# A change to a kernel

A Trainium2 kernel in raw Bass. Each change is traced through the code before it is run; then its result is given, and at the end why.

## The inputs

The reference program's inputs, by name, type and shape:

~~~text
L0_attn_x: float32 [2, 1024, 128]
L0_attn_time_maa_x: float32 [128]
L0_attn_time_maa: float32 [4, 1, 1, 128]
L0_attn_maa_w1: float32 [128, 128]
L0_attn_maa_w2: float32 [4, 32, 128]
L0_attn_decay_w1: float32 [64, 128]
L0_attn_decay_w2: float32 [64, 128]
L0_attn_aaa_w1: float32 [16, 128]
L0_attn_aaa_w2: float32 [16, 128]
L0_attn_kkk_w1: float32 [16, 128]
L0_attn_kkk_w2: float32 [16, 128]
L0_attn_gate_w1: float32 [128, 128]
L0_attn_gate_w2: float32 [128, 128]
L0_attn_ma_w1: float32 [16, 128]
L0_attn_ma_w2: float32 [16, 128]
L0_attn_mk_w1: float32 [16, 128]
L0_attn_mk_w2: float32 [16, 128]
L0_attn_time_decay: float32 [128]
L0_attn_time_faaaa: float32 [128]
L0_attn_time_aaaaa: float32 [128]
L0_attn_time_misc_a: float32 [128]
L0_attn_time_misc_k: float32 [128]
L0_attn_Wr: float32 [128, 128]
L0_attn_Wk: float32 [128, 128]
L0_attn_Wv: float32 [128, 128]
L0_attn_Wo: float32 [128, 128]
L0_attn_ln_w: float32 [128]
L0_attn_ln_b: float32 [128]
L0_ffn_Wqkv: float32 [6, 128, 3072]
L0_ffn_q_scale: float32 [6, 64]
L0_ffn_k_scale: float32 [6, 64]
L0_ffn_Wo: float32 [6, 1024, 128]
L0_ffn_ln_g: float32 [6, 128]
L0_ffn_ln_b: float32 [6, 128]
L0_ffn_W1: float32 [6, 128, 682]
L0_ffn_b1: float32 [6, 682]
L0_ffn_W2: float32 [6, 341, 128]
L0_ffn_b2: float32 [6, 128]
~~~

## The kernel

This version passes the check below. Parts that the changes do not touch are left out, as marked.

~~~python
from collections import namedtuple
from contextlib import ExitStack
import numpy as np
import concourse.bass as bass
from concourse import mybir
from concourse.bass import ds
F32 = mybir.dt.float32
BF16 = mybir.dt.bfloat16
ALU = mybir.AluOpType
ACT = mybir.ActivationFunctionType
AX = mybir.AxisListType.X
P = 128
B, T, C = 2, 1024, 128
# ... lines 14 to 17 left out
CHUNK = 32
CHUNKS = N // CHUNK
SEQ_CHUNKS = T // CHUNK
Y_EPS, NORM_FLOOR, LN_EPS = 0.00064, 1e-12, 1e-5
DEPTH, DH, WINDOW = 6, 64, 32
AH = 16
INNER = AH * DH
PAIRS = AH // 2
FF = int(C * 4 * 2 / 3)
FF_PARTS = [(at, min(P, FF - at)) for at in range(0, FF, P)]
# ... lines 28 to 33 left out
class Signal:
    def __init__(self, signals, name, per=1, credit=0):
        self.sem, self.per, self.credit = signals.semaphore(name), per, credit
    def after(self, turn, part=None):
        return (turn + self.credit) * self.per + (self.per if part is None else part)
# ... lines 39 to 46 left out
        sem = self.semaphore(name)
# ... lines 48 to 70 left out
def build_projections(nc, a, t, loads, banks, v_dram, v_rep, xx, mix):
    with PhaseSignals(nc) as sems, ExitStack() as ctx:
# ... lines 73 to 113 left out
        place = {what: i for i, what in enumerate(order)}
# ... lines 115 to 143 left out
        def _(pe):
            pe.wait_ge(loaded_first.sem, 16 * len(FIRST_LOADS))
            for i, (name, j) in enumerate(order):
# ... lines 147 to 226 left out
        def _(act):
# ... lines 228 to 239 left out
            for name, j in order:
# ... lines 241 to 253 left out
                outs, made = reads[name]
# ... lines 255 to 260 left out
                for out, (r0, r1), func, column in outs:
                    bias = 0.0 if column is None else vecs[r0:r1, column:column + 1]
                    nc.scalar.activation(out[r0:r1, cols(out, j)], bank(name, j)[r0:r1, :], func, bias=bias).then_inc(made.sem, 1)
def build_steps(nc, a, sems, ctx, t, banks, v_dram, v_rep, state, y, zy, x_mid, x):
# ... lines 265 to 317 left out
    U_BANKS, Y_BANKS, S_BANKS = (banks[0], banks[1]), (banks[2], banks[3]), (banks[4], banks[5])
# ... lines 319 to 321 left out
    O_BANKS = CHAIN_BANKS
    PART_BANKS, CENTRE_BANKS, VAR_BANKS = (banks[7], banks[4], banks[0], banks[5]), (banks[2], banks[0]), (banks[3], banks[7])
# ... lines 324 to 328 left out
    def place(j):
        return ORDER.index(j)
# ... lines 331 to 485 left out
    def vector(dve):
# ... lines 487 to 631 left out
        def add_x(j):
# ... lines 633 to 639 left out
            for i, n in enumerate(range(PER * j, PER * (j + 1))):
# ... lines 641 to 743 left out
    def tensor(pe):
# ... lines 745 to 796 left out
        def last_y(i):
# ... lines 798 to 801 left out
            mm = nc.tensor.matmul(Y_BANKS[(CHUNK - 1) % 2][:, 0:2 * CHUNKS], t["collect"][:, P * i:P * (i + 1)],
                                  m2[:, (CHUNK - 1) % 2, i, :, :].rearrange("p s c -> p (s c)"), start=(i == 0), stop=(i == HS - 1))
            if i == HS - 1:
                mm.then_inc(y_product.sem, 1)
        def quads(out, left, right, cols):
            for q in range(P // QUAD):
                part = slice(QUAD * q, QUAD * (q + 1))
                mm = nc.tensor.matmul(out[part, cols], left[part], right[part], start=True, stop=True, skip_group_check=True)
            return mm
# ... lines 811 to 822 left out
        def part_of_starts(c0, c1):
            for n in range(c0, c1):
                for s in range(B):
# ... lines 826 to 833 left out
                    mm = quads(PART_BANKS[j], spread[:, SEQ_CHUNKS * s + n, :], zy[:, s, CHUNK * n:CHUNK * (n + 1)], slice(at, at + CHUNK))
                    if n % (SEQ_CHUNKS // 2) == SEQ_CHUNKS // 2 - 1:
                        mm.then_inc(y_part.sem, 1)
# ... lines 837 to 848 left out
        def project(j):
# ... lines 850 to 854 left out
            for i, n in enumerate(range(PER * j, PER * (j + 1))):
                mm = nc.tensor.matmul(O_BANKS[place(j) % 2][:, C * i:C * (i + 1)], yc[:, P * n:P * (n + 1)], t["w_o"][:, :], start=True, stop=True)
            mm.then_inc(o_product.sem, 1)
        def turn_x(j):
# ... lines 859 to 861 left out
            for i, n in enumerate(range(PER * j, PER * (j + 1))):
# ... lines 863 to 901 left out
PAIR = 2
BLOCK_PAIRS = BLOCKS // PAIR
PT = PAIR * P
RING = WINDOW + PAIR * P
V_SLOTS = 4
QUARTERS = PAIRS // 2
LAYER_PARTS = (("wqkv", 0, 512), ("wqkv", 512, 1024), ("wqkv", 1024, 1536), ("wqkv", 1536, 2048), ("wqkv", 2048, 2560), ("wqkv", 2560, 3072),
               ("qk_gain", 0, 4 * DH), ("wo", 0, 512), ("wo", 512, 1024), ("w1", 0, 2 * FF), ("w2", 0, len(FF_PARTS) * C))
LOAD_TURNS = 8
LAYER_WIDTHS = (("wqkv", 3 * INNER), ("wo", INNER), ("w1", 2 * FF), ("w2", len(FF_PARTS) * C), ("qk_gain", 4 * DH))
def build_stream(nc, a, sems, ctx, banks, x, x_mid, early, mixed, out):
# ... lines 913 to 916 left out
    def two(name, shape):
        return [sb(f"{name}{u}", shape) for u in range(2)]
    ident, masks_f, spread_f, norm_gb, eps, b1, b2, tables, spread16, mask16, centring, mean_ones, floor, minus_floor = (
        early[n] for n in ("ident", "mask_f", "spread_f", "norm_gb", "eps", "b1", "b2", "tables", "spread16", "mask16", "centring", "mean_ones",
                           "floor", "minus_floor"))
    xf = sb("xf", (P, N))
    wqkv, wo, w1, w2, qk_gain = ((early[name], sb(f"{name}_1", (P, width))) for name, width in LAYER_WIDTHS)
    gains, v_tok = two("gains", (P, 4, DH)), [sb(f"v_tok{u}", (P, INNER)) for u in range(V_SLOTS)]
    squares = sb("squares", (P, 2 * INNER))
    rot = sb("rot", (P, 3, 2 * INNER))
    turned, qk, rnorm = rot[:, 1, :], (rot[:, 0, :], rot[:, 2, :]), two("rnorm", (P, 2 * AH))
    q_T, k_T = sb("q_T", (P, PAIRS, P)), sb("k_T", (P, PAIRS, RING))
    v_shift = two("v_shift", (P, INNER))
    probs, p_T = two("probs", (P, PAIRS, 2, DH)), two("p_T", (P, 2, AH, WINDOW))
    p_blocks = sb("p_blocks", (P, 2, AH, WINDOW))
    last_blocks = squares[:, 0:INNER].rearrange("p (g h k) -> p g h k", g=2, k=WINDOW)
    o_T = sb("o_T", (P, PAIRS, PT))
    peak, total = two("peak", (P, 2, PAIRS)), two("total", (P, AH))
    xm = sb("xm", (P, B, T + 1))
    cent_sq, rstd, xn, xn_T = (sb(n, (P, PT)) for n in ("cent_sq", "rstd", "xn", "xn_T"))
    gate_T, ff_T = sb("gate_T", (P, len(FF_PARTS), PT)), sb("ff_T", (P, len(FF_PARTS), PT))
    CONSTS = 9
    const_loaded, masks_made = sig("const_loaded", credit=0), sig("masks_made", credit=0)
    LAYER_LOADS = len(LAYER_PARTS)
    w_loaded = sig("w_loaded", per=16 * LAYER_LOADS, credit=0)
    cleared = sig("cleared", credit=0)
    CLEARED = 2
    cleared_early = sig("cleared_early", credit=0)
    CLEARED_EARLY = 3
    x_ready = sig("x_ready", per=2, credit=BLOCK_PAIRS)
    gains_made = sig("gains_made")
    qk_product, v_product, squared = sig("qk_product", per=4), sig("st_v_product", per=2), sig("squared", per=4)
    rotated, rot_added, ss_made, above_floor = sig("rotated", per=4), sig("rot_added", per=2), sig("ss_made", per=2), sig("above_floor")
    rnorm_log, rnorm_made, qk_made, v_read = sig("rnorm_log"), sig("rnorm_made"), sig("qk_made", per=2), sig("v_read", per=2)
    v_placed, p_placed = sig("v_placed", per=2 * 16), sig("p_placed", per=2 * WINDOWS * 16)
    last_placed = sig("last_placed", per=2 * WINDOWS * 16, credit=0)
    q_turned, qT_made, k_turned, kT_made, halo_made = sig("q_turned", per=2), sig("qT_made", per=2), sig("k_turned", per=2), sig("kT_made", per=2), sig("halo_made")
    s_product, peak_made, shifted, exp_made = sig("s_product"), sig("peak_made", per=2), sig("shifted", per=2), sig("exp_made")
    total_made, p_normed, p_turned = sig("total_made", per=2), sig("p_normed"), sig("p_turned")
    o_product, oT_made = sig("st_o_product", credit=V_SLOTS), sig("oT_made", per=2)
    y_product, xm_made, cent_product = sig("st_y_product"), sig("xm_made", per=2), sig("cent_product")
    cent_squared, var_product, var_log, rstd_made = sig("cent_squared"), sig("st_var_product"), sig("var_log"), sig("rstd_made")
    x_normed, xnT_made = sig("x_normed"), sig("xnT_made")
    gate_product, gate_made, a_product = sig("up_gate_product", per=2), sig("gate_made", per=3), sig("up_a_product", per=2)
    ff_made, y2_product = sig("ff_made", per=3), sig("y2_product")
    Q_BANKS, K_BANKS, V_BANKS, FF_BANK = (banks[1], banks[2]), (banks[0], banks[1]), (banks[2], banks[0]), banks[3]
    QK_BANKS = Q_BANKS + K_BANKS
    S_BANKS, T_BANKS = (banks[4], banks[5]), (banks[6], banks[7])
    LAST = STREAM - 1
    LAST_PAIR = LAST // PAIR
    LAST_S_BANKS, BESIDE_FF_BANK, FINAL_BANKS = (banks[0], banks[1]), banks[2], S_BANKS
    FINAL_PARTS = ((0, 4), (4, 8), (8, 12), (12, 14), (14, 16))
    final_stats, final_mv = sb("fi_stats", (P, BLOCKS, 6)), sb("fi_mv", (P, BLOCKS, 2))
    f_turned, f_added, f_counted, f_gathered, f_log, f_inverted, f_normed, f_stored = (
        sig(n, credit=0) for n in ("fi_turned", "fi_added", "fi_counted", "fi_gathered", "fi_log", "fi_inverted", "fi_normed", "fi_stored"))
    def s_banks(n):
        return LAST_S_BANKS if n == LAST else S_BANKS
    def o_banks(n):
# ... lines 975 to 980 stand in the diff
        return ap.rearrange("p (h d) -> p h d", d=DH)
    def shifted_tokens(buf, n, count):
        s, t0 = (n % BLOCKS) // SEQ_BLOCKS, P * (n % SEQ_BLOCKS)
        return buf[:, s, t0:t0 + count]
    def halves(buf, m):
        s, t0 = (PAIR * m % BLOCKS) // SEQ_BLOCKS, P * (PAIR * m % SEQ_BLOCKS)
        return [(slice(0, 64), buf[0:64, s, t0:t0 + PT]), (slice(64, P), buf[64:P, s, t0 + 1:t0 + 1 + PT])]
    def ring_at(n):
        return WINDOW + P * (n % 2)
    def stream(turn):
        for n in range(STREAM):
            def at(lag, stage, *which):
                if 0 <= n - lag < STREAM:
                    stage(n - lag, *which)
            def pair(lag, stage, *which):
                if 0 <= n - lag < STREAM and (n - lag) % PAIR == PAIR - 1:
                    stage((n - lag) // PAIR, *which)
            turn(at, pair)
    def load_part(sp, layer, name, c0, c1):
        tile = {"wqkv": wqkv, "wo": wo, "w1": w1, "w2": w2, "qk_gain": qk_gain}[name][layer % 2]
        if name == "qk_gain":
            sp.dma_start(tile[:, :], a[name][ds(layer, 1), :].to_broadcast([P, c1])).then_inc(w_loaded.sem, 16)
        else:
            sp.dma_start(tile[:, c0:c1], a[name][ds(layer, 1), :, c0:c1].rearrange("l p n -> p (l n)")).then_inc(w_loaded.sem, 16)
    def place_last(queue, first, end):
        queue.wait_ge(p_turned.sem, p_turned.after(LAST))
        queue.wait_ge(o_product.sem, o_product.after(LAST - 2))
        for w in range(first, end):
            for half in range(2):
                row = DH * (w // 2) + WINDOW * half
                queue.dma_start(p_T[LAST % 2][row:row + WINDOW, w % 2, :, :],
                                last_blocks[WINDOW * w:WINDOW * (w + 1), half, :, :]).then_inc(last_placed.sem, 16)
    def load_early(sp):
        for tile, name in ((ident, "ident"), (masks_f, "mask"), (spread_f, "mask_spread"), (norm_gb, "norm_gb"), (eps, "eps"), (b1, "b1"), (b2, "b2")):
            sp.dma_start(tile[:, :], a[name]).then_inc(const_loaded.sem, 16)
        for h in range(2):
            part = slice(SEQ_BLOCKS // 2 * h, SEQ_BLOCKS // 2 * (h + 1))
            sp.dma_start(tables[:, part, :], a["tables"][:, part, :]).then_inc(const_loaded.sem, 16)
        for part in LAYER_PARTS:
            load_part(sp, 0, *part)
    def sync(sp):
        def place_v(n):
            u, tok, last = n % 2, v_tok[n % V_SLOTS], v_tok[(n - 1) % V_SLOTS]
            sp.wait_ge(v_read.sem, v_read.after(n))
            sp.wait_ge(o_product.sem, o_product.after(n - 2))
            sp.wait_ge(v_placed.sem, v_placed.after(n - 1))
            sp.dma_start(v_shift[u][WINDOW:P, :], tok[0:P - WINDOW, :]).then_inc(v_placed.sem, 16)
            sp.dma_start(v_shift[u][0:WINDOW, :], last[P - WINDOW:P, :]).then_inc(v_placed.sem, 16)
        def place_p(n):
            sp.wait_ge(p_turned.sem, p_turned.after(n))
            sp.wait_ge(o_product.sem, o_product.after(n - 2))
            sp.wait_ge(p_placed.sem, p_placed.after(n - 1))
            for w in range(WINDOWS):
                for half in range(2):
                    row = DH * (w // 2) + WINDOW * half
                    sp.dma_start(p_T[n % 2][row:row + WINDOW, w % 2, :, :], p_blocks[WINDOW * w:WINDOW * (w + 1), half, :, :]).then_inc(p_placed.sem, 16)
        def place(n):
            if n >= LAG_P:
                place_p(n - LAG_P)
            place_v(n)
# ... lines 1041 to 1045 left out
        for layer in range(DEPTH - 1):
            for n in range(BLOCKS):
# ... lines 1048 to 1051 left out
                for i, part in enumerate(LAYER_PARTS):
# ... lines 1053 to 1067 left out
    def gpsimd(pool):
# ... lines 1069 to 1076 left out
        def table_gains(n):
            pool.wait_ge(w_loaded.sem, w_loaded.after(n // BLOCKS))
            pool.wait_ge(rotated.sem, rotated.after(n - 2))
            nc.gpsimd.tensor_tensor(out=gains[n % 2][:, :, :].rearrange("p f d -> p (f d)"),
                                    in0=tables[:, ds(n % SEQ_BLOCKS, 1), :].rearrange("p n c -> p (n c)"),
                                    in1=layer_cols(qk_gain, n, 4 * DH), op=ALU.mult).then_inc(gains_made.sem, 1)
# ... lines 1083 to 1123 left out
    def tensor(pe):
        for s in (qk_product, v_product, q_turned, k_turned, s_product, o_product, y_product, cent_product,
                  var_product, gate_product, a_product, y2_product):
# ... lines 1127 to 1130 left out
        def project_qk(n, i):
            if i == 0:
                pe.wait_ge(x_ready.sem, x_ready.after(n // PAIR - BLOCK_PAIRS))
# ... lines 1134 to 1141 left out
            nc.tensor.matmul(QK_BANKS[i][:, :], shifted_tokens(x, n, P), layer_cols(wqkv, n, 3 * INNER, 512 * i, 512),
                             start=True, stop=True).then_inc(qk_product.sem, 1)
        def project_v(n, i):
            pe.wait_ge(rotated.sem, rotated.after(n, 2 + i))
            nc.tensor.matmul(V_BANKS[i][:, :], shifted_tokens(x, n, P), layer_cols(wqkv, n, 3 * INNER, 2 * INNER + 512 * i, 512),
                             start=True, stop=True).then_inc(v_product.sem, 1)
        def transposes(outs, turned, source, read, n):
            for i in range(PAIRS):
                if i % 4 == 0:
                    pe.wait_ge(read.sem, read.after(n, i // 4 + 1))
                mm = nc.tensor.transpose(outs[i // 4][:, P * (i % 4):P * (i % 4 + 1)], source[:, P * i:P * (i + 1)], ident[:, :])
                if i % 4 == 3:
                    mm.then_inc(turned.sem, 1)
        def turn_q(n):
# ... lines 1156 to 1159 left out
            else:
                transposes(S_BANKS, q_turned, qk[n % 2][:, 0:INNER], oT_made, n - 2)
        def turn_k(n):
            pe.wait_ge(qk_made.sem, qk_made.after(n, 2))
            transposes(T_BANKS, k_turned, qk[n % 2][:, INNER:2 * INNER], kT_made, n - 1)
# ... lines 1165 to 1170 left out
                                 mask[rows].to_broadcast([DH, PAIRS, 2 * WINDOW]), start=True, stop=False, skip_group_check=True)
        def scores(n, q):
            if q == 0:
                pe.wait_ge(kT_made.sem, kT_made.after(n))
                pe.wait_ge(halo_made.sem, halo_made.after(n // 2))
            for a_ in (2 * q, 2 * q + 1):
                for w in range(WINDOWS):
                    for p in range(2):
                        at, rows = WINDOW * w, slice(DH * p, DH * (p + 1))
                        keys = ring_at(n) - WINDOW + at
                        mm = nc.tensor.matmul(s_banks(n)[p][at:at + WINDOW, 2 * WINDOW * a_:2 * WINDOW * (a_ + 1)],
                                              q_T[rows, a_, at:at + WINDOW], k_T[rows, a_, keys:keys + 2 * WINDOW],
                                              start=False, stop=True, skip_group_check=True)
            if q == QUARTERS - 1:
                mm.then_inc(s_product.sem, 1)
        def outputs(n, q):
            if q == 0:
                if n < LAST - 1:
                    pe.wait_ge(shifted.sem, shifted.after(n + 1))
                elif n == LAST - 1:
                    pe.wait_ge(kT_made.sem, kT_made.after(LAST))
                else:
                    pe.wait_ge(shifted.sem, shifted.after(n))
                pe.wait_ge(v_read.sem, v_read.after(n))
                pe.wait_ge(v_placed.sem, v_placed.after(n))
                if n == LAST:
                    pe.wait_ge(last_placed.sem, last_placed.after(0))
                else:
                    pe.wait_ge(p_placed.sem, p_placed.after(n))
            for a_ in (2 * q, 2 * q + 1):
                for turn_ in range(2):
                    v = v_tok[n % V_SLOTS] if turn_ else v_shift[n % 2]
                    for g in range(2):
                        for p in range(2):
                            rows, head = slice(DH * g, DH * (g + 1)), 2 * a_ + p
                            at = DH * a_ + WINDOW * turn_
                            mm = nc.tensor.matmul(o_banks(n)[g][DH * p:DH * (p + 1), at:at + WINDOW], v[rows, DH * head:DH * (head + 1)],
                                                  p_T[n % 2][rows, turn_, head, :], start=True, stop=True, skip_group_check=True)
            if q == QUARTERS - 1:
                mm.then_inc(o_product.sem, 1)
        def project_o(m, h):
            n = PAIR * m
            if h == 0:
                pe.wait_ge(oT_made.sem, oT_made.after(n + 1))
                if m == LAST_PAIR - 1:
                    pe.wait_ge(v_read.sem, v_read.after(LAST))
                elif m == LAST_PAIR:
                    pe.wait_ge(x_ready.sem, x_ready.after(m - 2))
                else:
                    pe.wait_ge(x_ready.sem, x_ready.after(m - 1))
            for i in range(PAIRS // 2 * h, PAIRS // 2 * (h + 1)):
                mm = nc.tensor.matmul(ff_bank(m)[:, 0:PT], layer_cols(wo, n, INNER, C * i, C), o_T[:, i, :],
                                      start=(i == 0), stop=(i == PAIRS - 1))
            if h == 1:
                mm.then_inc(y_product.sem, 1)
        def centres(m):
            pe.wait_ge(xm_made.sem, xm_made.after(m))
            nc.tensor.matmul(ff_bank(m)[:, 0:PT], centring[:, :], shifted_tokens(xm, PAIR * m, PT), start=True, stop=True).then_inc(cent_product.sem, 1)
# ... lines 1229 to 1252 stand in the diff
                w = layer_cols(w2, PAIR * m, len(FF_PARTS) * C, C * i, C)
                mm = nc.tensor.matmul(ff_bank(m)[:, 0:PT], w[0:size], ff_T[0:size, i, :], start=(i == 0), stop=(i == len(FF_PARTS) - 1))
            mm.then_inc(y2_product.sem, 1)
        def turn(at, pair):
            at(2, turn_k)
            at(1, project_v, 1)
            pair(6, up_gate_tail)
            at(2, turn_q)
            at(0, project_qk, 0)
            pair(6, up_a_full)
            pair(5, variances)
            at(0, project_qk, 1)
            pair(6, up_a_tail)
            at(2, masks)
            at(2, scores, 0)
            at(2, scores, 1)
            at(2, scores, 2)
            at(2, scores, 3)
            at(0, project_qk, 2)
            pair(6, down)
            at(0, project_qk, 3)
            pair(5, up_gate_full)
            at(0, project_v, 0)
            pair(4, project_o, 0)
            pair(4, project_o, 1)
            at(3, outputs, 0)
            at(3, outputs, 1)
            at(3, outputs, 2)
            at(3, outputs, 3)
            pair(4, centres)
# ... lines 1283 to 1289 stand in the diff
            for n in range(n0, n1):
                mm = nc.tensor.transpose(FINAL_BANKS[part % 2][:, C * (n - n0):C * (n - n0 + 1)], xf[:, P * n:P * (n + 1)], ident[:, :])
            mm.then_inc(f_turned.sem, 1)
        def attend(stage, n):
            for q in range(QUARTERS):
                stage(n, q)
        m = LAST_PAIR
        project_v(LAST, 1)
        turn_k(LAST - 1)
        turn_q(LAST - 1)
        variances(m - 2)
        masks(LAST - 1)
        attend(scores, LAST - 1)
        turn_q(LAST)
        up_gate_full(m - 2)
        turn_k(LAST)
        masks(LAST)
        attend(scores, LAST)
        up_gate_tail(m - 2)
        attend(outputs, LAST - 2)
        up_a_full(m - 2)
        up_a_tail(m - 2)
        project_o(m - 1, 0)
# ... lines 1313 to 1338 stand in the diff
        for s in (squared, above_floor, rnorm_log, rnorm_made, v_read, qT_made, kT_made, exp_made, oT_made,
                  cent_squared, var_log, rstd_made, xnT_made, gate_made):
            act.sem_inc(s.sem, s.credit * s.per)
        act.wait_ge(const_loaded.sem, 16 * CONSTS)
        act.wait_ge(cleared.sem, CLEARED)
        act.wait_ge(cleared_early.sem, CLEARED_EARLY)
        act.wait_ge(*mixed)
        def square(n, i):
            act.wait_ge(ss_made.sem, ss_made.after(n - 1, i // 2 + 1))
            act.wait_ge(qk_product.sem, qk_product.after(n, i + 1))
            nc.scalar.activation(squares[:, 512 * i:512 * (i + 1)], QK_BANKS[i][:, :], ACT.Square).then_inc(squared.sem, 1)
        def inverse_norms(n):
            r = rnorm[n % 2][:, :]
            act.wait_ge(ss_made.sem, ss_made.after(n))
            nc.scalar.activation(r, r, ACT.Relu, bias=minus_floor[:, :]).then_inc(above_floor.sem, 1)
            act.wait_ge(above_floor.sem, above_floor.after(n))
            nc.scalar.activation(r, r, ACT.Ln, bias=floor[:, :]).then_inc(rnorm_log.sem, 1)
            act.wait_ge(rnorm_log.sem, rnorm_log.after(n))
            nc.scalar.activation(r, r, ACT.Exp, scale=-0.5).then_inc(rnorm_made.sem, 1)
        def read_v(n, i):
            act.wait_ge(o_product.sem, o_product.after(n - V_SLOTS))
            act.wait_ge(v_placed.sem, v_placed.after(n - V_SLOTS + 1))
            act.wait_ge(v_product.sem, v_product.after(n, i + 1))
            nc.scalar.activation(v_tok[n % V_SLOTS][:, 512 * i:512 * (i + 1)], V_BANKS[i][:, :], ACT.Copy).then_inc(v_read.sem, 1)
        def read_q(n):
            act.wait_ge(s_product.sem, s_product.after(n - 1))
            for i in range(2):
                act.wait_ge(q_turned.sem, q_turned.after(n, i + 1))
                nc.scalar.activation(q_T[:, 4 * i:4 * i + 4, :].rearrange("p a t -> p (a t)"), s_banks(n)[i][:, :], ACT.Copy).then_inc(qT_made.sem, 1)
        def read_k(n):
            act.wait_ge(s_product.sem, s_product.after(n - 1))
            for i in range(2):
                act.wait_ge(k_turned.sem, k_turned.after(n, i + 1))
                nc.scalar.activation(k_T[:, 4 * i:4 * i + 4, ring_at(n):ring_at(n) + P],
                                     T_BANKS[i][:, :].rearrange("p (a t) -> p a t", a=4), ACT.Copy).then_inc(kT_made.sem, 1)
        def exponent(n):
            act.wait_ge(shifted.sem, shifted.after(n))
            pr = probs[n % 2][:, :, :, :].rearrange("p a b d -> p (a b d)")
            nc.scalar.activation(pr, pr, ACT.Exp, scale=QK_SCALE).then_inc(exp_made.sem, 1)
        def read_o(n):
            act.wait_ge(y_product.sem, y_product.after(n // PAIR - 1))
            act.wait_ge(o_product.sem, o_product.after(n))
            at = P * (n % PAIR)
            for g in range(2):
                nc.scalar.activation(o_T[:, :, at + DH * g:at + DH * (g + 1)], o_banks(n)[g][:, :].rearrange("p (a t) -> p a t", t=DH),
                                     ACT.Copy).then_inc(oT_made.sem, 1)
        def square_cent(m):
            act.wait_ge(cent_product.sem, cent_product.after(m))
            act.wait_ge(var_product.sem, var_product.after(m - 1))
            nc.scalar.activation(cent_sq[:, :], ff_bank(m)[:, 0:PT], ACT.Square).then_inc(cent_squared.sem, 1)
        def inverse_sigma(m):
            act.wait_ge(var_product.sem, var_product.after(m))
            act.wait_ge(x_normed.sem, x_normed.after(m - 1))
            nc.scalar.activation(rstd[:, :], ff_bank(m)[:, PT:2 * PT], ACT.Ln, bias=eps[:, :]).then_inc(var_log.sem, 1)
            act.wait_ge(var_log.sem, var_log.after(m))
            nc.scalar.activation(rstd[:, :], rstd[:, :], ACT.Exp, scale=-0.5).then_inc(rstd_made.sem, 1)
        def affine(m):
            act.wait_ge(x_normed.sem, x_normed.after(m))
            act.wait_ge(a_product.sem, a_product.after(m - 1))
            layer = m // BLOCK_PAIRS
            nc.scalar.activation(xn_T[:, :], xn[:, :], ACT.Identity, scale=norm_gb[:, layer:layer + 1],
                                 bias=norm_gb[:, layer + DEPTH:layer + DEPTH + 1]).then_inc(xnT_made.sem, 1)
        def gelu(m, i):
# ... lines 1402 to 1408 stand in the diff
            gelu(m, 1)
        def gelu_tail(m):
            gelu(m, 2)
        def logs_and_exps(m):
            nc.scalar.preload_act_table_set("natural_log_exp_and_others")
        def turn(at, pair):
            at(2, read_k)
            pair(6, gelu_tail)
            at(1, read_v, 1)
            at(2, read_q)
            at(0, square, 0)
            pair(5, inverse_sigma)
            pair(6, logs_and_exps)
            at(0, square, 1)
            at(1, inverse_norms)
            pair(5, affine)
            at(0, square, 2)
            at(0, square, 3)
            at(2, exponent)
            at(0, read_v, 0)
            pair(5, gelu_full)
            at(3, read_o)
            pair(4, square_cent)
        stream(turn)
        def final_inverse(part, n0, n1):
            var = final_mv[:, n0:n1, 1]
            act.wait_ge(f_gathered.sem, n1)
            nc.scalar.activation(var, var, ACT.Ln, bias=eps[:, :]).then_inc(f_log.sem, 1)
            act.wait_ge(f_log.sem, part + 1)
            nc.scalar.activation(var, var, ACT.Exp, scale=-0.5).then_inc(f_inverted.sem, 1)
        m = LAST_PAIR
        inverse_norms(LAST)
        read_v(LAST, 1)
        read_k(LAST - 1)
        read_q(LAST - 1)
        inverse_sigma(m - 2)
        affine(m - 2)
        read_q(LAST)
        exponent(LAST - 1)
        read_k(LAST)
        gelu_full(m - 2)
        gelu_tail(m - 2)
        logs_and_exps(m - 2)
        exponent(LAST)
        read_o(LAST - 2)
        place_last(act, WINDOWS // 2, WINDOWS)
        square_cent(m - 1)
        inverse_sigma(m - 1)
        affine(m - 1)
        read_o(LAST - 1)
        read_o(LAST)
        gelu_full(m - 1)
        gelu_tail(m - 1)
        logs_and_exps(m - 1)
        square_cent(m)
        inverse_sigma(m)
        final_inverse(0, 0, 12)
        affine(m)
# ... lines 1467 to 1471 left out
    def vector(dve):
# ... lines 1473 to 1477 left out
        for s in (x_ready, rotated, ss_made, peak_made, shifted, total_made, p_turned, xm_made, x_normed, ff_made):
            dve.sem_inc(s.sem, s.credit * s.per)
        dve.wait_ge(const_loaded.sem, 16 * CONSTS)
        dve.wait_ge(cleared.sem, CLEARED)
        dve.wait_ge(cleared_early.sem, CLEARED_EARLY)
        def rotate(n, i):
            u = n % 2
            dve.wait_ge(squared.sem, squared.after(n, i + 1))
            if i == 0:
                dve.wait_ge(gains_made.sem, gains_made.after(n))
                dve.wait_ge(q_turned.sem, q_turned.after(n - 2))
            if i == 2:
                dve.wait_ge(k_turned.sem, k_turned.after(n - 2))
            if i % 2 == 0:
                dve.wait_ge(rot_added.sem, rot_added.after(n - 1, i // 2 + 1))
            cols, src = slice(512 * i, 512 * (i + 1)), by_head(QK_BANKS[i][:, :])
            both = rot[:, u:u + 2, cols].rearrange("p f (h d) -> p f h d", d=DH)
            pair_of_gains = gains[u][:, 2 * (i // 2):2 * (i // 2) + 2, :]
            nc.vector.tensor_tensor(both, src.unsqueeze(1).to_broadcast([P, 2, 8, DH]), pair_of_gains.unsqueeze(2).to_broadcast([P, 2, 8, DH]),
                                    ALU.mult).then_inc(rotated.sem, 1)
        def norms(n, h):
            dve.wait_ge(squared.sem, squared.after(n, 2 * h + 2))
            dve.wait_ge(qk_made.sem, qk_made.after(n - 2))
            nc.vector.reduce_sum(rnorm[n % 2][:, AH * h:AH * (h + 1)], by_head(squares[:, INNER * h:INNER * (h + 1)]), AX).then_inc(ss_made.sem, 1)
        def peaks(n):
            dve.wait_ge(s_product.sem, s_product.after(n))
            for p in range(2):
                s = s_banks(n)[p][:, :].rearrange("p (a k) -> p a k", a=PAIRS)
                nc.vector.reduce_max(peak[n % 2][:, p, :], s, AX).then_inc(peak_made.sem, 1)
        def shifts(n):
            dve.wait_ge(p_turned.sem, p_turned.after(n - 2))
            for p in range(2):
                s = s_banks(n)[p][:, :].rearrange("p (a k) -> p a k", a=PAIRS)
                dve.wait_ge(peak_made.sem, peak_made.after(n, p + 1))
                nc.vector.tensor_tensor(probs[n % 2][:, :, p, :], s, peak[n % 2][:, p, :].unsqueeze(2).to_broadcast([P, PAIRS, DH]),
                                        ALU.subtract).then_inc(shifted.sem, 1)
        def totals(n):
            u = n % 2
            dve.wait_ge(exp_made.sem, exp_made.after(n))
            dve.wait_ge(p_normed.sem, p_normed.after(n - 2))
            nc.vector.reduce_sum(total[u][:, :], probs[u][:, :, :, :].rearrange("p a b d -> p (a b) d"), AX).then_inc(total_made.sem, 1)
            dve.wait_ge(total_made.sem, total_made.after(n, 1))
            nc.vector.reciprocal(total[u][:, :], total[u][:, :]).then_inc(total_made.sem, 1)
        def turn_p(n):
            dve.wait_ge(p_normed.sem, p_normed.after(n))
            if n == LAST:
                dve.wait_ge(ss_made.sem, ss_made.after(n))
            else:
                dve.wait_ge(p_placed.sem, p_placed.after(n - 1))
            nc.vector.transpose(last_blocks if n == LAST else p_blocks[:, :, :, :], probs[n % 2][:, :, :, :].rearrange("t a p (g k) -> t g (a p) k", k=WINDOW)).then_inc(p_turned.sem, 1)
        def add_attention(m):
            dve.wait_ge(y_product.sem, y_product.after(m))
            for (rows, to), (_, old) in zip(halves(xm, m), halves(x, m)):
                nc.vector.tensor_tensor(to, ff_bank(m)[rows, 0:PT], old, ALU.add).then_inc(xm_made.sem, 1)
        def norm_x(m):
            dve.wait_ge(rstd_made.sem, rstd_made.after(m))
            dve.wait_ge(xnT_made.sem, xnT_made.after(m - 1))
            nc.vector.tensor_tensor(xn[:, :], ff_bank(m)[:, 0:PT], rstd[:, :], ALU.mult).then_inc(x_normed.sem, 1)
        def gated(m, i):
            size, col = FF_PARTS[i][1], (m // BLOCK_PAIRS) * 2 * len(FF_PARTS) + i
# ... lines 1538 to 1544 stand in the diff
            gated(m, 0)
            gated(m, 1)
        def gated_tail(m):
            gated(m, 2)
        def add_ffn(m):
            layer = m // BLOCK_PAIRS
            dve.wait_ge(y2_product.sem, y2_product.after(m))
            if layer < DEPTH - 1:
                outs = [to for _, to in halves(x, m)]
            else:
                t0 = PT * (m % BLOCK_PAIRS)
                outs = [xf[0:64, t0:t0 + PT], xf[64:P, t0:t0 + PT]]
            for to, (rows, mid) in zip(outs, halves(xm, m)):
                nc.vector.scalar_tensor_tensor(out=to, in0=ff_bank(m)[rows, 0:PT], scalar=b2[rows, layer:layer + 1], in1=mid,
                                               op0=ALU.add, op1=ALU.add).then_inc(x_ready.sem, 1)
        def turn(at, pair):
            at(3, turn_p)
            pair(6, gated_full)
            at(0, rotate, 0)
            pair(6, gated_tail)
            pair(5, norm_x)
            at(0, rotate, 1)
            at(2, peaks)
            at(2, shifts)
            pair(6, add_ffn)
            at(0, rotate, 2)
            at(2, totals)
            at(0, norms, 0)
            pair(4, add_attention)
            at(0, rotate, 3)
            at(0, norms, 1)
        stream(turn)
        def final_add(part):
            n0, n1 = FINAL_PARTS[part]
            dve.wait_ge(f_turned.sem, part + 1)
            nc.vector.tensor_tensor(x_mid[:, n0:n1, :], FINAL_BANKS[part % 2][:, 0:C * (n1 - n0)].rearrange("p (n c) -> p n c", c=C),
                                    x_mid[:, n0:n1, :], ALU.add).then_inc(f_added.sem, 1)
            dve.wait_ge(f_added.sem, part + 1)
            for n in range(n0, n1):
                nc.vector.bn_stats(final_stats[:, n, :], x_mid[:, n, :]).then_inc(f_counted.sem, 1)
            for n in range(n0, n1):
                dve.wait_ge(f_counted.sem, n + 1)
                nc.vector.bn_aggr(final_mv[:, n, :], final_stats[:, n, :]).then_inc(f_gathered.sem, 1)
        def final_norm(part, n0, n1):
            dve.wait_ge(f_inverted.sem, part + 1)
            for n in range(n0, n1):
                nc.vector.tensor_scalar(x_mid[:, n, :], x_mid[:, n, :], final_mv[:, n, 0:1], final_mv[:, n, 1:2],
                                        ALU.subtract, ALU.mult).then_inc(f_normed.sem, 1)
        m = LAST_PAIR
        turn_p(LAST - 2)
        norm_x(m - 2)
        peaks(LAST - 1)
        shifts(LAST - 1)
        totals(LAST - 1)
        peaks(LAST)
        shifts(LAST)
        turn_p(LAST - 1)
        totals(LAST)
        gated_full(m - 2)
        gated_tail(m - 2)
# ... lines 1605 to 1622 stand in the diff
        final_norm(1, 12, 14)
        final_norm(2, 14, 16)
    return Programs(sync, scalar, vector, gpsimd, tensor), load_early
def early_tiles(sb):
    e = {"ident": sb("st_ident", (P, P)), "mask_f": sb("masks_f", (P, 2 * 2 * WINDOW)), "spread_f": sb("mask_spread_f", (P, P)),
         "norm_gb": sb("norm_gb", (P, 2 * DEPTH)), "eps": sb("eps", (P, 1)), "b1": sb("b1", (P, DEPTH * 2 * len(FF_PARTS))), "b2": sb("b2", (P, DEPTH)),
         "tables": sb("tables", (P, SEQ_BLOCKS, 4 * DH)), "spread16": sb("mask_spread16", (P, P), BF16), "mask16": sb("mask16", (P, 2, 2 * WINDOW), BF16),
         "centring": sb("centring", (P, P)), "mean_ones": sb("mean_ones", (P, P)), "floor": sb("norm_floor", (P, 1)), "minus_floor": sb("norm_minus_floor", (P, 1))}
    for name, width in LAYER_WIDTHS:
        e[name] = sb(f"{name}_0", (P, width))
    return e
def build_program(nc, a, out):
    with ExitStack() as ctx:
        def sb(name, shape, dt=F32):
            return ctx.enter_context(nc.sbuf_tensor(name, list(shape), dt))
        banks = [ctx.enter_context(nc.psum_tensor(f"bank{i}", [P, GROUP], F32)) for i in range(8)]
        x_mid, x = sb("x_mid", (P, BLOCKS, C)), sb("x", (P, B, T + 1))
        early = early_tiles(sb)
        v_dram = nc.dram_tensor("v_by_step", [P, N], F32, kind="Internal").ap()
        with ExitStack() as mixing:
            def mix_sb(name, shape):
                return mixing.enter_context(nc.sbuf_tensor(name + "_sb", list(shape), F32))
            t = mix_inputs(mix_sb)
            loads = list(t)
            for name in ("r", "k", "v", "g", "z", "w", "a", "mk", "kkraw"):
                t[name] = mix_sb(name, (P, N))
            state = t["xT"][:, 0:2 * HS * CHUNKS].rearrange("p (s w) -> p s w", s=2)
            v_rep = mix_sb("v_rep0", (P, HS, STEPS, CHUNKS))
            xx, mix = x_mid[:, :, :].rearrange("p n c -> p (n c)"), x[:, :, :].rearrange("p b t -> p (b t)")[:, 0:N]
            build_projections(nc, a, t, loads, banks, v_dram, v_rep, xx, mix)
            sems = ctx.enter_context(PhaseSignals(nc))
            steps, mixed = build_steps(nc, a, sems, mixing, t, banks, v_dram, v_rep, state, xx, x[:, :, 1:T + 1], x_mid, x)
        stream, load_early = build_stream(nc, a, sems, ctx, banks, x, x_mid, early, mixed, out)
        with nc.Block() as block:
            @block.sync
            def _(sp):
                load_early(sp)
                steps.sync(sp)
                stream.sync(sp)
            @block.scalar
            def _(act):
                steps.scalar(act)
                stream.scalar(act)
            @block.vector
            def _(dve):
                steps.vector(dve)
                stream.vector(dve)
            @block.gpsimd
            def _(pool):
                steps.gpsimd(pool)
                stream.gpsimd(pool)
            @block.tensor
            def _(pe):
                steps.tensor(pe)
                stream.tensor(pe)
def layouts(L):
    f = np.float32
    def asn(name, shape=None):
# ... lines 1681 to 1719 left out
def stream_layouts(L):
# ... lines 1721 to 1727 left out
    out["w1"] = np.ascontiguousarray(asn("W1"))
    w2 = np.zeros((DEPTH, len(FF_PARTS) * P, C), f)
    w2[:, 0:FF] = asn("W2")
    out["w2"] = np.ascontiguousarray(w2.reshape(DEPTH, len(FF_PARTS), P, C).transpose(0, 2, 1, 3).reshape(DEPTH, P, len(FF_PARTS) * C))
    b1 = np.zeros((DEPTH, 2, len(FF_PARTS) * P), f)
    b1[:, :, 0:FF] = asn("b1").reshape(DEPTH, 2, FF)
# ... lines 1734 to 1743 left out
    parts = []
    for s in (scale, f(1.0) / scale):
        parts += [np.concatenate([cos * s, cos * s], 1), np.concatenate([sin * s, -sin * s], 1)]
    tab = np.stack(parts, 1).astype(f).reshape(SEQ_BLOCKS, P, 2, 2, DH)
# ... lines 1748 to 1769 left out
~~~

## The check

Each version is built for the chip and then run in the instruction-level simulator with its race detector on. The run must end, and the outputs must be finite and agree with the reference within bounds. A version can fail by a data race, a semaphore race, a deadlock, NaN or inf, wrong values, a read of memory that it has not written, or a refusal by the build. The simulator fills memory that was never written with NaN and refuses most reads of bytes that still belong to an earlier tile.

## Change 1, to the kernel above

~~~diff
--- before.py
+++ after.py
@@ -975,6 +975,15 @@
         return T_BANKS if n == LAST - 1 else s_banks(n)
     def ff_bank(m):
         return BESIDE_FF_BANK if m == LAST_PAIR - 1 else FF_BANK
+    TAIL_BANKS = {LAST_PAIR - 1: (T_BANKS[1], T_BANKS[0]), LAST_PAIR: (LAST_S_BANKS[1], LAST_S_BANKS[0])}
+    def gate_place(m, i):
+        if m in TAIL_BANKS and i == 2:
+            return TAIL_BANKS[m][1][:, 0:PT]
+        return ff_bank(m)[:, PT * (i % 2):PT * (i % 2 + 1)]
+    def a_place(m, i):
+        if m not in TAIL_BANKS:
+            return ff_bank(m)[:, PT * (i % 2):PT * (i % 2 + 1)]
+        return ff_bank(m)[:, 0:PT] if i == 2 else TAIL_BANKS[m][0][:, PT * i:PT * (i + 1)]
     def layer_cols(tile, n, width, at=0, size=None):
         return tile[(n // BLOCKS) % 2][:, at:at + (width if size is None else size)]
     def by_head(ap):
@@ -1229,24 +1238,31 @@
         def variances(m):
             pe.wait_ge(cent_squared.sem, cent_squared.after(m))
             nc.tensor.matmul(ff_bank(m)[:, PT:2 * PT], mean_ones[:, :], cent_sq[:, :], start=True, stop=True).then_inc(var_product.sem, 1)
-        def up(m, parts, at, made):
-            for j, i in enumerate(parts):
+        def up(m, parts, at, made, place):
+            for i in parts:
                 f0, size = FF_PARTS[i]
-                mm = nc.tensor.matmul(ff_bank(m)[0:size, PT * j:PT * (j + 1)], layer_cols(w1, PAIR * m, 2 * FF, at + f0, size), xn_T[:, :],
+                mm = nc.tensor.matmul(place(m, i)[0:size, :], layer_cols(w1, PAIR * m, 2 * FF, at + f0, size), xn_T[:, :],
                                       start=True, stop=True)
             mm.then_inc(made.sem, 1)
         def up_gate_full(m):
             pe.wait_ge(xnT_made.sem, xnT_made.after(m))
-            up(m, (0, 1), FF, gate_product)
+            up(m, (0, 1), FF, gate_product, gate_place)
         def up_gate_tail(m):
-            pe.wait_ge(gate_made.sem, gate_made.after(m, 2))
-            up(m, (2,), FF, gate_product)
+            if m in TAIL_BANKS:
+                pe.wait_ge(oT_made.sem, oT_made.after(LAST - 1 if m < LAST_PAIR else LAST))
+            else:
+                pe.wait_ge(gate_made.sem, gate_made.after(m, 2))
+            up(m, (2,), FF, gate_product, gate_place)
         def up_a_full(m):
-            pe.wait_ge(gate_made.sem, gate_made.after(m))
-            up(m, (0, 1), 0, a_product)
+            if m not in TAIL_BANKS:
+                pe.wait_ge(gate_made.sem, gate_made.after(m))
+            up(m, (0, 1), 0, a_product, a_place)
         def up_a_tail(m):
-            pe.wait_ge(ff_made.sem, ff_made.after(m, 2))
-            up(m, (2,), 0, a_product)
+            if m in TAIL_BANKS:
+                pe.wait_ge(gate_made.sem, gate_made.after(m, 2))
+            else:
+                pe.wait_ge(ff_made.sem, ff_made.after(m, 2))
+            up(m, (2,), 0, a_product, a_place)
         def down(m):
             pe.wait_ge(ff_made.sem, ff_made.after(m))
             for i, (_, size) in enumerate(FF_PARTS):
@@ -1283,7 +1299,7 @@
         stream(turn)
         def final_turn(part):
             n0, n1 = FINAL_PARTS[part]
-            pe.wait_ge(oT_made.sem, oT_made.after(LAST - 1))
+            pe.wait_ge(oT_made.sem, oT_made.after(LAST - 2))
             if part >= 2:
                 pe.wait_ge(f_added.sem, part - 1)
             pe.wait_ge(x_ready.sem, x_ready.after((DEPTH - 1) * BLOCK_PAIRS + n1 // PAIR - 1))
@@ -1313,26 +1329,26 @@
         project_o(m - 1, 1)
         down(m - 2)
         centres(m - 1)
+        final_turn(0)
         attend(outputs, LAST - 1)
         variances(m - 1)
+        final_turn(1)
         attend(outputs, LAST)
         up_gate_full(m - 1)
-        final_turn(0)
-        final_turn(1)
+        up_gate_tail(m - 1)
+        up_a_full(m - 1)
+        up_a_tail(m - 1)
         project_o(m, 0)
-        up_gate_tail(m - 1)
         project_o(m, 1)
+        final_turn(2)
         centres(m)
-        up_a_full(m - 1)
+        down(m - 1)
         variances(m)
-        up_a_tail(m - 1)
-        final_turn(2)
-        down(m - 1)
         up_gate_full(m)
         up_gate_tail(m)
         up_a_full(m)
+        up_a_tail(m)
         final_turn(3)
-        up_a_tail(m)
         down(m)
         final_turn(4)
     def scalar(act):
@@ -1402,7 +1418,7 @@
             size, col = FF_PARTS[i][1], (m // BLOCK_PAIRS) * 2 * len(FF_PARTS) + len(FF_PARTS) + i
             act.wait_ge(gate_product.sem, gate_product.after(m, 1 + i // 2))
             act.wait_ge(ff_made.sem, ff_made.after(m - 1))
-            nc.scalar.activation(gate_T[0:size, i, :], ff_bank(m)[0:size, PT * (i % 2):PT * (i % 2 + 1)], ACT.Gelu,
+            nc.scalar.activation(gate_T[0:size, i, :], gate_place(m, i)[0:size, :], ACT.Gelu,
                                  bias=b1[0:size, col:col + 1]).then_inc(gate_made.sem, 1)
         def gelu_full(m):
             gelu(m, 0)
@@ -1538,7 +1554,7 @@
             dve.wait_ge(a_product.sem, a_product.after(m, 1 + i // 2))
             dve.wait_ge(gate_made.sem, gate_made.after(m, i + 1))
             dve.wait_ge(y2_product.sem, y2_product.after(m - 1))
-            nc.vector.scalar_tensor_tensor(out=ff_T[0:size, i, :], in0=ff_bank(m)[0:size, PT * (i % 2):PT * (i % 2 + 1)],
+            nc.vector.scalar_tensor_tensor(out=ff_T[0:size, i, :], in0=a_place(m, i)[0:size, :],
                                            scalar=b1[0:size, col:col + 1], in1=gate_T[0:size, i, :],
                                            op0=ALU.add, op1=ALU.mult).then_inc(ff_made.sem, 1)
         def gated_full(m):
@@ -1605,18 +1621,18 @@
         turn_p(LAST)
         add_attention(m - 1)
         add_ffn(m - 2)
+        final_add(0)
         norm_x(m - 1)
-        final_add(0)
         final_add(1)
         add_attention(m)
         gated_full(m - 1)
+        gated_tail(m - 1)
         final_add(2)
         norm_x(m)
-        gated_tail(m - 1)
         add_ffn(m - 1)
         final_norm(0, 0, 12)
+        final_add(3)
         gated_full(m)
-        final_add(3)
         gated_tail(m)
         add_ffn(m)
         final_add(4)
~~~

### Trace

1. The hunks in order.
 - New `TAIL_BANKS`, `gate_place` and `a_place` choose PSUM places for the up products of the last two pairs.
 - `up` and its four callers take places. The waits of both tails change, and `up_a_full` loses its wait for those pairs.
 - `final_turn` waits for `oT_made.after(LAST - 2)` instead of `LAST - 1`.
 - The TensorE epilogue is reordered.
 - `gelu` reads `gate_place` and `gated` reads `a_place`.
 - The VectorE epilogue is reordered: `final_add(0)` moves before `norm_x(m - 1)`, `gated_tail(m - 1)` moves up, and `final_add(3)` moves before `gated_full(m)`.

2. Numbers. N = 2048 gives 16 blocks and 8 pairs a layer. With six layers LAST = 95 and LAST_PAIR = 47, taking STREAM as 16 × 6 (its own line is left out). PT = 256 columns, half a bank. FF = 341 gives parts of 128, 128 and 85.
 - Pair 46: `ff_bank` is bank 2, gate 2 goes to bank 6, a0 and a1 to bank 7, a2 to bank 2 columns 0:256.
 - Pair 47: `ff_bank` is bank 3, gate 2 goes to bank 0, a0 and a1 to bank 1, a2 to bank 3 columns 0:256.
 - `o_banks(93)` is (4, 5), `o_banks(94)` is (6, 7), `o_banks(95)` is (0, 1).

3. Do earlier pairs keep their places? The old index j was 0, 1 for parts 0, 1 and 0 for part 2. `i % 2` gives the same three, and pairs up to 45 are not keys of `TAIL_BANKS`. The slice `place(m, i)[0:size, :]` has at most 128 rows and 256 columns. ScalarE and VectorE may read PSUM, and each `gated` still has one PSUM tensor input. Closed.

4. Can `final_turn(0)` overwrite bank 4 while it is still read? Its last earlier use is `outputs(93)`, read by `read_o(93)`, whose two activations both increment `oT_made` (per=2). `after(LAST - 2)` asks for both. `outputs(94)` and `outputs(95)` use other banks, so the weaker wait covers banks 4 and 5. Parts 0 and 1 also wait for `x_ready` of pairs 41 and 43, both added to `xf` before pair 45. Parts 2, 3 and 4 wait for `f_added` 1, 2 and 3, which is VectorE's read of the same bank two parts earlier. Safe.

5. Pair 46, gates. `up_gate_full(46)` waits for `xnT_made(46)`. That follows `x_normed(46)`, VectorE's read of bank 2's centred half, which follows `rstd_made`, after ScalarE's read of the variance half. Both halves are free. `up_gate_tail(46)` waits for `oT_made.after(94)`: both reads of banks 6 and 7 have ended, so bank 6 is free.

6. `up_a_full(46)` has no wait of its own and writes bank 7. Is anything still reading it? The TensorE queue has already passed the `oT_made.after(94)` wait, and that count includes the read of bank 7. Meanwhile ScalarE reads gates from banks 2 and 6, so no bank is shared between a writer and a reader.

7. `up_a_tail(46)` writes bank 2 columns 0:256. ScalarE's gate reads 0 and 1 both lie in bank 2, and `gate_made.after(m, 2)` counts both. Gate 2 lies in bank 6, so not waiting for the third read is harmless. VectorE reads a0 and a1 from bank 7. `gated(46, 2)` waits for `a_product.after(m, 2)`, put on the tail's matmul; the Trainium skill's TensorE page states that matmuls complete in program order, so one increment on the last of a group covers that group. `down(46)` then waits for all three `ff_made`, the last being VectorE's read of bank 2.

8. Pair 47. `up_gate_tail(47)` waits for `oT_made.after(95)`, both reads of banks 0 and 1. Nothing printed afterwards uses those banks otherwise. `up_a_full(47)` is behind that wait, and `up_a_tail(47)` behind two gate reads of bank 3. `up_gate_full(47)` follows `norm_x(47)` through `xnT_made`, as for pair 46. `project_o(47)` reuses bank 3 after `x_ready.after(45)`, VectorE's last read of y2 there.

9. SBUF reuse. `affine(47)` rewrites `xn_T` after `a_product.after(46)`, the last of the four up groups in the unchanged order gate, gate tail, a, a tail. `gate_T` is rewritten after `ff_made(46)`, and `ff_T` after `y2_product(46)`. These waits remain in `affine`, `gelu` and `gated`.

10. Does the reorder form a cycle around pair 46? TensorE: `up_gate_full(46)`, both tails and a parts, `project_o(47)`, `final_turn(2)`, `centres(47)`, `down(46)`, `variances(47)`.
 - `up_a_tail(46)` needs `gelu(46, 0)` and `gelu(46, 1)`. ScalarE reaches them after `read_o(95)`, which needs `outputs(95)`, earlier on TensorE. They need nothing from VectorE's later work.
 - VectorE's `add_attention(47)` needs `project_o(47)`, which needs only `oT_made(95)` and `x_ready(45)`.
 - Then `gated_full(46)` and `gated_tail(46)` need the a products, issued before, and three gelus; `down(46)` follows.
 - `final_add(2)` needs `final_turn(2)`, which needs `f_added` 1. `norm_x(47)` needs `variances(47)`, which waits for `square_cent(47)` after `gelu_tail(46)`.
 Every edge points backward.

11. The start: `final_add(0)` now sits before `norm_x(46)`. `final_turn(0)` follows `centres(46)`, which needs `add_attention(46)`, earlier on VectorE. `final_turn(1)` precedes `outputs(95)` and needs nothing later, so `final_add(1)` is met too.

12. The end: `final_add(3)` blocks VectorE before `gated_full(47)`. Does `final_turn(3)` need gated work of pair 47? Before it stand `up_a_full(47)` and `up_a_tail(47)`, the latter now waiting only for two gelus; `final_turn(3)` itself needs `x_ready(46)`, from `add_ffn(46)`, already earlier on VectorE, and `f_added` 2. The gelus need `ff_made(46)` and `xnT_made(47)`, both earlier. No cycle.

13. ScalarE lines 1467 to 1471 are left out. Before the change `final_turn(3)` came after `up_a_full(47)`, which waited for all three gelus of pair 47, so a `final_inverse(1)` needing parts 12 and 13 had to follow them in the passing version. The new order asks for no more. `final_inverse(0, 0, 12)` needs `f_gathered` 12, from `final_add` 0, 1 and 2, all before `final_norm(0, 0, 12)` on VectorE.

14. Semaphore counts: each `gate_product`, `a_product`, `ff_made`, `f_turned` and `f_added` keeps its number, its one engine and its part order 0 to 4. No wait can be met by another turn's increment.

15. Accumulation flags: the up groups have `start=True, stop=True`, so nothing carries over from the attention outputs formerly in banks 0, 1, 6 and 7. a0 and a1 share a bank with disjoint columns, each a single matmul. Stale bits are harmless.

16. No fault was found. The riskiest new access is `up_a_full(m - 1)` writing bank 7 with no wait of its own; `pe.wait_ge(oT_made.sem, oT_made.after(LAST - 1 if m < LAST_PAIR else LAST))` in the preceding `up_gate_tail` closes it. The forecast is a pass, the remaining doubt lying in the lines left out.

Verdict before the run: it passes the check (chance of passing: 92 in 100).

### Result

The version passed the check.

## Why change 1 passed

A near version failed with a data race:

~~~text
PsumBankConflict: PSUM bank conflict (core 0): Activation READ(bank6) and the earlier PE WRITE(bank6) both use PSUM bank 6, partitions 0-31, and nothing orders them: the earlier instruction is PE instruction #16462 and engine Activation is only synchronized with PE instructions through #16459.
Prior Instruction I-34771 :  PE Matmult out=[dt.float32@bank6_set+256:[[512, 85], [1, 256]]] in=[dt.float32@xn_T_set:[[256, 128], [1, 256]], dt.float32@w1_1_set+256:[[682, 128], [1, 85]]] start_tensor_calc=True stop_tensor_calc=True tile_size=(128, 128) tile_position=(0, 0)  update:S[up_a_product]++1
[cut]
~~~

From that version to this one:

~~~diff
--- before.py
+++ after.py
@@ -984,5 +984,5 @@
         if m not in TAIL_BANKS:
             return ff_bank(m)[:, PT * (i % 2):PT * (i % 2 + 1)]
-        return TAIL_BANKS[m][1][:, PT:2 * PT] if i == 2 else TAIL_BANKS[m][0][:, PT * i:PT * (i + 1)]
+        return ff_bank(m)[:, 0:PT] if i == 2 else TAIL_BANKS[m][0][:, PT * i:PT * (i + 1)]
     def layer_cols(tile, n, width, at=0, size=None):
         return tile[(n // BLOCKS) % 2][:, at:at + (width if size is None else size)]
@@ -1259,5 +1259,7 @@
             up(m, (0, 1), 0, a_product, a_place)
         def up_a_tail(m):
-            if m not in TAIL_BANKS:
+            if m in TAIL_BANKS:
+                pe.wait_ge(gate_made.sem, gate_made.after(m, 2))
+            else:
                 pe.wait_ge(ff_made.sem, ff_made.after(m, 2))
             up(m, (2,), 0, a_product, a_place)
~~~

The place most easily broken is where part 2 of the "a" product goes for the last two pairs. `up_a_tail` for those pairs no longer waits for `ff_made`, so its target must be free by some other line. Here `a_place` returns `ff_bank(m)[:, 0:PT]` for `i == 2`, and `pe.wait_ge(gate_made.sem, gate_made.after(m, 2))` holds the matmul until ScalarE has read gates 0 and 1, the only gates in that bank. Gate 2 lies in `TAIL_BANKS[m][1]`, which no later product writes while it is read.

The near version put a2 in `TAIL_BANKS[m][1][:, PT:2 * PT]`, the other half of gate 2's bank, with no wait. The message shows that: a TensorE write to `bank6_set+256` of 85 rows, updating `up_a_product`, and an Activation read of bank 6, ordered only through PE #16459 while the write is #16462. The read is likely gelu of gate 2, whose wait reaches `up_gate_tail`; two a-matmuls and then a2 follow it.

The columns are disjoint, but the rule, from the message and the skill's PSUM page, goes by bank and 32-partition quadrant. For pair 46 bank 7 is covered by the wait on `oT_made` of block 94 in `up_gate_tail`.

On a chip. No chip run of this version is shown, and a pass in the simulator leaves that open.

The trace in hindsight. The forecast was right. Steps 6 and 7 decided it: a0 and a1 sit in a bank that no gate uses, and a2 goes back to the gate bank only after two gelus. Recounted: PT 256, parts 128, 128 and 85, pairs 46 and 47 with banks 2, 6, 7 and 3, 0, 1, `oT_made` of blocks 94 and 95; all agree. Step 13 leans on left-out ScalarE lines; the pass settles that the final inverses there form no cycle with the new order in the simulator. Step 2's block count assumed a left-out line; the message's `w1_1_set` fits it, since layer 5 is odd, while bank 6 at +256 does not depend on that count.

To carry over. When matmul outputs are spread over more PSUM banks so that waits can be dropped, list for each new write which engine may still be reading any column of that bank, since disjoint columns of one bank and quadrant still conflict.
